# A change to a kernel

A Trainium2 kernel in raw Bass. Each change is traced through the code before it is run; then its result is given, and at the end why.

## The reference

~~~python
import numpy as np
import jax
import jax.numpy as jnp
def _softmax(x, axis=-1):
    return jax.nn.softmax(x, axis=axis)
def _gelu(x):
    return jax.nn.gelu(x, approximate=True)
def _silu(x):
    return jax.nn.silu(x)
def _sigmoid(x):
    return jax.nn.sigmoid(x)
def _layernorm(x, axis=-1, eps=1e-05):
    m = jnp.mean(x, axis=axis, keepdims=True)
    v = jnp.var(x, axis=axis, keepdims=True)
    return (x - m) / jnp.sqrt(v + eps)
def _scatter_add(tgt, idx, src, axis=0):
    return tgt.at[idx].add(src)
def _segment_sum(src, seg, n):
    return jax.ops.segment_sum(src, seg, n)
kernel_name = 'mk_lm_tower_d1_tok_ids1024_r4_374486'
def setup_inputs(seed: int=0):
    np.random.seed(seed)
    _w = jnp.asarray
    def _rec_inputs():
        import jax
        import jax.numpy as jnp
        _rk = jax.random.key(seed)
        x = jax.random.randint(jax.random.fold_in(_rk, 1), (16, 512), 0, 12564, jnp.int32)
        return x
    x = _rec_inputs()
    def _L0_tok_setup():
        import jax, jax.numpy as jnp
        import numpy as np
        TOKENS = 50257
        DIMS = 256
        BATCH = 4
        SEQ = 1024
        key = jax.random.key(seed)
        k1, k2 = jax.random.split(key)
        x = jax.random.randint(k1, (BATCH, SEQ), 0, TOKENS, dtype=jnp.int64 if jax.config.jax_enable_x64 else jnp.int32)
        W = jax.random.normal(k2, (DIMS, TOKENS), dtype=jnp.float32) * (1.0 / np.sqrt(TOKENS))
        return {'x': x, 'W': W}
    _L0_tok_all = _L0_tok_setup()
    _L0_tok_in = {k: v for k, v in _L0_tok_all.items() if k in ('W',)}
    del _L0_tok_all
    def _L0_attn_setup():
        import jax, jax.numpy as jnp
        import numpy as np
        B_SZ, T, D_IN, H = (8, 256, 256, 256)
        key = jax.random.key(seed)
        ks = jax.random.split(key, 9)
        lim_u = 1.0 / np.sqrt(D_IN)
        return {'x': jax.random.normal(ks[0], (B_SZ, T, D_IN), dtype=jnp.float32), 'W_u': jax.random.uniform(ks[1], (H, D_IN), jnp.float32, -lim_u, lim_u), 'b_u': jax.random.uniform(ks[2], (H,), jnp.float32, -lim_u, lim_u), 'W_g': jax.random.uniform(ks[3], (H, D_IN), jnp.float32, -lim_u, lim_u), 'b_g': jax.random.uniform(ks[4], (H,), jnp.float32, -lim_u, lim_u), 'A': jnp.eye(H, dtype=jnp.float32) * 0.6, 'Bm': jax.random.normal(ks[5], (H, H), dtype=jnp.float32), 'Cm': jax.random.normal(ks[6], (H, H), dtype=jnp.float32), 'D': jax.random.normal(ks[7], (H,), dtype=jnp.float32)}
    _L0_attn_all = _L0_attn_setup()
    _L0_attn_in = {k: v for k, v in _L0_attn_all.items() if k in ('W_u', 'b_u', 'W_g', 'b_g', 'A', 'Bm', 'Cm', 'D')}
    del _L0_attn_all
    def _L0_ffn_setup():
        import jax, jax.numpy as jnp
        import numpy as np
        DIM = 256
        HIDDEN = 768
        SCALE = 1.0 / 127.0
        def _dequant(w_int, dtype):
            return w_int.astype(dtype) * jnp.asarray(SCALE, dtype)
        key = jax.random.key(seed)
        k_x, k_g, k_u, k_d = jax.random.split(key, 4)
        x = jax.random.normal(k_x, (4, 512, DIM), dtype=jnp.float32)
        w_gate = jax.random.randint(k_g, (HIDDEN, DIM), -127, 128, dtype=jnp.int32)
        w_up = jax.random.randint(k_u, (HIDDEN, DIM), -127, 128, dtype=jnp.int32)
        w_down = jax.random.randint(k_d, (DIM, HIDDEN), -127, 128, dtype=jnp.int32)
        return {'x': x, 'w_gate': w_gate, 'w_up': w_up, 'w_down': w_down}
    _L0_ffn_all = _L0_ffn_setup()
    _L0_ffn_in = {k: v for k, v in _L0_ffn_all.items() if k in ('w_gate', 'w_up', 'w_down')}
    del _L0_ffn_all
    return {'x': x, 'L0_tok_W': _L0_tok_in['W'], 'L0_attn_W_u': _L0_attn_in['W_u'], 'L0_attn_b_u': _L0_attn_in['b_u'], 'L0_attn_W_g': _L0_attn_in['W_g'], 'L0_attn_b_g': _L0_attn_in['b_g'], 'L0_attn_A': _L0_attn_in['A'], 'L0_attn_Bm': _L0_attn_in['Bm'], 'L0_attn_Cm': _L0_attn_in['Cm'], 'L0_attn_D': _L0_attn_in['D'], 'L0_ffn_w_gate': _L0_ffn_in['w_gate'], 'L0_ffn_w_up': _L0_ffn_in['w_up'], 'L0_ffn_w_down': _L0_ffn_in['w_down']}
def reference(x, L0_tok_W, L0_attn_W_u, L0_attn_b_u, L0_attn_W_g, L0_attn_b_g, L0_attn_A, L0_attn_Bm, L0_attn_Cm, L0_attn_D, L0_ffn_w_gate, L0_ffn_w_up, L0_ffn_w_down):
    import jax
    import jax.numpy as jnp
    def _L0_tok_ref(x, W):
        import jax, jax.numpy as jnp
        import numpy as np
        TOKENS = 50257
        DIMS = 256
        BATCH = 4
        SEQ = 1024
        return jnp.take(W.T, x, axis=0)
    def _L0_attn_ref(x, W_u, b_u, W_g, b_g, A, Bm, Cm, D):
        import jax, jax.numpy as jnp
        import numpy as np
        B_SZ, T, D_IN, H = (8, 256, 256, 256)
        u = jax.nn.gelu(jnp.einsum('btd,hd->bth', x, W_u) + b_u, approximate=False) * jax.nn.sigmoid(jnp.einsum('btd,hd->bth', x, W_g) + b_g)
        uB = jnp.einsum('btd,hd->tbh', u, Bm)
        def step(s, uB_t):
            s = s @ A.T + uB_t
            y = s @ Cm.T + D
            return (s, y)
        s0 = jnp.zeros((x.shape[0], A.shape[0]), dtype=x.dtype)
        _, ys = jax.lax.scan(step, s0, uB)
        return jnp.transpose(ys, (1, 0, 2))
    def _L0_ffn_ref(x, w_gate, w_up, w_down):
        import jax, jax.numpy as jnp
        import numpy as np
        DIM = 256
        HIDDEN = 768
        SCALE = 1.0 / 127.0
        def _dequant(w_int, dtype):
            return w_int.astype(dtype) * jnp.asarray(SCALE, dtype)
        wg = _dequant(w_gate, x.dtype)
        wu = _dequant(w_up, x.dtype)
        wd = _dequant(w_down, x.dtype)
        gate = jnp.einsum('bsd,hd->bsh', x, wg)
        up = jnp.einsum('bsd,hd->bsh', x, wu)
        h = jax.nn.silu(gate) * up
        return jnp.einsum('bsh,dh->bsd', h, wd)
    h = _L0_tok_ref(x, L0_tok_W)
    h = h + _L0_attn_ref(_layernorm(h, axis=-1), L0_attn_W_u, L0_attn_b_u, L0_attn_W_g, L0_attn_b_g, L0_attn_A, L0_attn_Bm, L0_attn_Cm, L0_attn_D)
    h = h + _L0_ffn_ref(_layernorm(h, axis=-1), L0_ffn_w_gate, L0_ffn_w_up, L0_ffn_w_down)
    return h
_drawn_inputs = setup_inputs
def setup_inputs(seed=0):
    import zlib
    import numpy as np
    out = dict(_drawn_inputs(seed))
    spreads = {}
    factors = {}
    for name, (base, spread) in spreads.items():
        noise = np.random.default_rng([zlib.crc32(name.encode()), seed]).standard_normal(out[name].shape)
        drawn = base * np.exp(spread * noise) if base else spread * noise
        out[name] = jnp.asarray(drawn.astype(out[name].dtype))
    for name, factor in factors.items():
        out[name] = (out[name] * factor).astype(out[name].dtype)
    return out
~~~

## The kernel

This version passes the check below. Parts that the changes do not touch are left out, as marked.

~~~python
from contextlib import ExitStack
import concourse.bass as bass
from concourse import mybir
F32 = mybir.dt.float32
F32R = mybir.dt.float32r
I32 = mybir.dt.int32
ALU = mybir.AluOpType
ACT = mybir.ActivationFunctionType
P = 128
BATCH, SEQ, DIM = 16, 512, 256
STEPS = 16
CHUNKS = SEQ // STEPS
COLS = BATCH * CHUNKS
GROUPS = COLS // P
KD = DIM // P
HIDDEN = 768
KH = HIDDEN // P
INNER = 4
OUTER = CHUNKS // INNER
FF_PARTS = 6
HI, LO = 0, 1
SCALE = 1.0 / 127.0
EPS = 1e-5
SPLIT = ((HI, HI), (HI, LO), (LO, HI))
H_SLOTS = 3
def build(nc, x, table, wu, bu, wg, bg, a_t, a_n, bm, cm, d, w_gate, w_up, w_down, out):
    ctx = ExitStack()
    phase1 = ExitStack()
    phase2 = ExitStack()
    with ctx:
        def sb(name, shape, dt, stack=ctx):
            return stack.enter_context(nc.sbuf_tensor(name, shape, dt))
        def sem(name):
            return ctx.enter_context(nc.semaphore(name))
        hres = sb("hres", [P, STEPS * GROUPS, DIM], F32)
        w_ff = sb("w_ff", [P, 2, FF_PARTS * HIDDEN], F32R)
        xn = sb("xn", [P, GROUPS, DIM], F32)
        xT = sb("xT", [P, 2, KD, COLS], F32R)
        sT = sb("sT", [P, 2, KD, COLS], F32R)
        split12 = sb("split12", [P, 12 * DIM], F32R)
        work8 = sb("work8", [P, 4, COLS], F32)
        ident = sb("ident", [P, P], F32)
        bias = sb("bias", [P, 2, KD], F32)
        bn = sb("bn", [P, GROUPS, 6], F32)
# ... lines 45 to 48 left out
        lo_max = sb("lo_max", [P, FF_PARTS + 1], F32)
        lo_all = sb("lo_all", [P, 1], F32)
        wide = sb("wide", [P, 1], I32)
        m16 = sb("m16", [P, KD, DIM], F32)
        w_gu = w_ff[:, :, 0:4 * HIDDEN].rearrange("p s (k n) -> p s k n", k=KD)
        w_dn = w_ff[:, :, 4 * HIDDEN:].rearrange("p s (k n) -> p s k n", k=KH)
        an = split12[:, 0:4 * DIM].rearrange("p (s k n) -> p s k n", s=2, k=KD)
        ct = split12[:, 4 * DIM:8 * DIM].rearrange("p (s k n) -> p s k n", s=2, k=KD)
        hT = split12[:, :].rearrange("p (m s n) -> p m s n", m=H_SLOTS, s=2)
        s_end = work8[:, 0:2, :]
        start = work8[:, 2:4, :]
        ends_i = s_end.rearrange("p k (bq i) -> p k i bq", i=INNER)
# ... lines 61 to 66 left out
        hid = work8[:, 2:4, :]
        raw = sb("raw", [P, 6, KD, DIM], F32, phase1)
        w1 = sb("w1", [P, 4, 2, KD, DIM], F32R, phase1)
        stage = sb("stage", [P, 2, GROUPS, DIM], F32, phase1)
        idx_t = sb("idx_t", [P, 2, GROUPS], I32, phase1)
        idx = sb("idx", [P, GROUPS, STEPS], I32, phase1)
        d_row = sb("d_row", [P, DIM], F32, phase1)
        acts = sb("acts", [P, 4, COLS], F32, phase1)
# ... lines 75 to 81 left out
        raw_dn = raw[:, 0:3, :, :].rearrange("p a k n -> p (a k) n").bitcast(I32)
        at, wut, wgt, bt = 0, 1, 2, 3
        phase1.close()
        hm = sb("hm", [P, STEPS, 2, KD, DIM], F32R, phase2)
        phase2.close()
        xt_ps = ctx.enter_context(nc.psum_tensor("xt_ps", [P, 2, COLS], F32))
        up_ps = ctx.enter_context(nc.psum_tensor("up_ps", [P, 4, COLS], F32))
        st_ps = ctx.enter_context(nc.psum_tensor("st_ps", [P, 2, COLS], F32))
# ... lines 90 to 93 left out
        gathered = [sem("gathered0"), sem("gathered1")]
# ... lines 95 to 111 left out
        lomax_set = sem("lomax_set")
        loall_set = sem("loall_set")
        wide_set = sem("wide_set")
# ... lines 115 to 133 left out
        hmhi_set = sem("hmhi_set")
        hmlo_set = sem("hmlo_set")
        starthi_set = sem("starthi_set")
        startlo_set = sem("startlo_set")
        corr_done = sem("corr_done")
        h2_set = sem("h2_set")
# ... lines 140 to 142 left out
        hhi_set = sem("hhi_set")
        hlo_set = sem("hlo_set")
# ... lines 145 to 149 left out
        def inside(t, first, end):
            return first <= t < end if isinstance(t, int) else True
        carrier = {e.engine: e.alloc_register("wait_carrier") for e in (nc.vector, nc.gpsimd)}
        def wait_alone(eng, semaphore, count):
            if not isinstance(count, int):
                eng.reg_add(carrier[eng.engine], count, 0)
                count = carrier[eng.engine]
            eng.wait_ge(const_set, 2)
            eng.wait_ge(semaphore, count)
# ... lines 159 to 161 left out
        def _(sp):
            sp.dma_start(idx[:, :, :], x.rearrange("(g p j) -> p g j", p=P, j=STEPS)).then_inc(ld_idx, 16)
            def load(n, w, loaded):
                sp.dma_start(raw[:, n, :, :], w.rearrange("(k p) n -> p k n", p=P)).then_inc(loaded, 16)
            load(0, a_t, ld_a)
            load(1, a_n, ld_a)
            load(2, wu, ld_ug)
            load(3, wg, ld_ug)
            sp.dma_start(d_row[:, :], d.partition_broadcast(P)).then_inc(ld_small, 16)
            with nc.allow_non_contiguous_dma("two vectors of 256 values"):
                sp.dma_start(bias[:, 0, :], bu.rearrange("(k p) -> p k", p=P)).then_inc(ld_small, 16)
                sp.dma_start(bias[:, 1, :], bg.rearrange("(k p) -> p k", p=P)).then_inc(ld_small, 16)
            load(4, bm, ld_w)
            load(5, cm, ld_w)
            sp.dma_start(raw_gu[:, :, :], w_gate.rearrange("(k p) n -> p k n", p=P)).then_inc(ld_gu, 16)
            sp.wait_ge(whi_set, 6)
            sp.wait_ge(wlo_set, 6)
            sp.wait_ge(pow_done, 2)
            sp.dma_start(raw_dn, w_down.rearrange("(k p) n -> p k n", p=P)).then_inc(ld_dn, 16)
            sp.wait_ge(fflo_set, 1)
            sp.dma_start(raw_gu[:, :, :], w_up.rearrange("(k p) n -> p k n", p=P)).then_inc(ld_gu, 16)
            with sp.Fori(0, STEPS) as j:
                sp.wait_ge(out_set, 2 * j + 2)
                sp.dma_start(out_v[:, :, j, :], tiles(j)).then_inc(stored, 16)
            sp.wait_ge(stored, 16 * STEPS)
        @block.gpsimd
        def _(pool):
# ... lines 189 to 194 left out
            def gather(j, p):
                pool.tensor_copy(idx_t[:, p, :], idx[:, :, j]).then_inc(idx_set, 1)
                wait_alone(pool, idx_set, j + 1)
                for g in range(GROUPS):
                    pool.indirect_dma_start(
                        out=stage[:, p, g, :], out_offset=None, in_=table,
                        in_offset=bass.IndirectOffsetOnAxis(ap=idx_t[:, p, g:g + 1], axis=0),
                    ).then_inc(gathered[p], 16)
            def rstd_of(n):
                wait_alone(pool, mv_set, n + 1)
                pool.tensor_scalar(var_eps[:, :], mv[:, :, 1], EPS, None, ALU.add).then_inc(eps_set, 1)
                pool.wait_ge(eps_set, n + 1)
                pool.tensor_tensor(rstd[:, :], var_eps[:, :], neg_half[:, :], ALU.pow).then_inc(rstd_set, 1)
            gather(0, 0)
            gather(1, 1)
            pool.wait_ge(ld_small, 48)
            def tile_in(j, p, n_even, more):
                pool.wait_ge(gathered[p], (n_even + 1) * GROUPS * 16)
                pool.sem_inc(rows_in, 1)
                pool.tensor_tensor(tiles(j), stage[:, p, :, :],
                                   d_row[:, None, :].to_broadcast([P, GROUPS, DIM]), ALU.add).then_inc(hres_set, 1)
                rstd_of(j)
                if more:
# ... lines 218 to 225 left out
            pool.wait_ge(ld_gu, 16)
            pool.tensor_copy(w_gu[:, HI, :, 0:HIDDEN], raw_gu[:, :, :]).then_inc(ffhi_set, 1)
            pool.wait_ge(ld_dn, 16)
            pool.tensor_copy(w_dn[:, HI, :, :], raw_dn).then_inc(ffhi_set, 1)
            pool.wait_ge(ld_gu, 32)
            pool.tensor_copy(w_gu[:, HI, :, HIDDEN:], raw_gu[:, :, :]).then_inc(ffhi_set, 1)
            pool.wait_ge(lomax_set, FF_PARTS + 1)
            pool.partition_all_reduce(lo_all[:, :], lo_max[:, FF_PARTS:], P, bass.bass_isa.ReduceOp.max).then_inc(loall_set, 1)
            def hid_lo(j, m):
                pool.wait_ge(hhi_set, KH * j + m + 1)
                pool.tensor_tensor(hT[:, m % H_SLOTS, LO, :], hid[:, m % 2, :],
                                   hT[:, m % H_SLOTS, HI, :].bitcast(F32), ALU.subtract).then_inc(hlo_set, 1)
            rstd_of(STEPS)
            def tile_ff(j, more):
                for m in range(KH):
                    hid_lo(j, m)
                    if m == 2 and more:
                        rstd_of(STEPS + j + 1)
            with pool.Fori(0, STEPS - 1) as j:
                tile_ff(j, True)
            tile_ff(STEPS - 1, False)
        @block.tensor
        def _(pe):
            def product(ps, w, m, r, first=True, last=True):
                n = 0
                for k in range(KD):
                    for ws, rs in SPLIT:
                        mm = pe.matmul(ps, w[:, ws, k, m * P:(m + 1) * P], r[:, rs, k, :],
                                       start=first and n == 0, stop=last and n == KD * len(SPLIT) - 1)
                        n += 1
                return mm
            def transposes(n):
                pe.wait_ge(xn_set, n + 1)
                for k in range(KD):
                    for g in range(GROUPS):
                        t = pe.transpose(xt_ps[:, k, g * P:(g + 1) * P], xn[:, g, k * P:(k + 1) * P], ident[:, :])
                    t.then_inc(xt_done, 1)
            def tokens(w, r, done):
                for b in range(2):
                    for g in range(2):
                        n = 0
                        for k in range(KD):
                            for ws, rs in SPLIT:
                                c = (2 * b + g) * P
                                mm = pe.matmul(tok_ps[:, b, g, :], w[:, ws, k, c:c + P], r[:, rs, k, :],
                                               start=n == 0, stop=n == KD * len(SPLIT) - 1)
                                n += 1
                    mm.then_inc(done, 1)
            def power(r, banks):
                if r == 0:
                    pe.wait_ge(ld_a, 32)
                else:
                    pe.wait_ge(pow_set, 2 * r)
                flipped, plain = powers_of_a[r]
                for side in range(2 if r < 5 else 1):
                    w, moving = (plain, flipped) if side == 0 else (flipped, plain)
                    for m in range(KD):
                        for k in range(KD):
                            mm = pe.matmul(banks[:, side, m * DIM:(m + 1) * DIM],
                                           w[:, k, m * P:(m + 1) * P], moving[:, k, :], start=k == 0, stop=k == KD - 1)
                    mm.then_inc(pow_done, 1)
            def ug(j, m):
                pe.wait_ge(xlo_set, 2 * j + 2)
                if inside(j, 1, STEPS):
                    pe.wait_ge(act_set, 2 * j + m - 1)
                product(up_ps[:, 2 * m, :], w1[:, wut], m, xT)
                product(up_ps[:, 2 * m + 1, :], w1[:, wgt], m, xT).then_inc(ug_done, 1)
            def states(j):
                pe.wait_ge(vlo_set, 2 * j + 2)
# ... lines 295 to 299 left out
                for m in range(KD):
                    mm = product(st_ps[:, m, :], w1[:, bt], m, vT, last=not inside(j, 1, STEPS))
                    if not inside(j, 1, STEPS):
                        mm.then_inc(s_done, 1)
                if not inside(j, 1, STEPS):
                    return
                mm.then_inc(bv_done, 1)
                for m in range(KD):
                    product(st_ps[:, m, :], w1[:, at], m, sT, first=False).then_inc(s_done, 1)
            def outputs(j):
                pe.wait_ge(slo_set, 2 * j + 2)
                pe.wait_ge(xlo_set, min(2 * (j + 3), 2 * STEPS) if isinstance(j, int) else 2 * (j + 3))
                if inside(j, 1, STEPS):
                    pe.wait_ge(y_added, 2 * j)
                tokens(sT, ct, y_done)
            def step(j):
                if inside(j, 0, STEPS - 1):
                    ug(j + 1, 0)
                if inside(j, 1, STEPS):
                    outputs(j - 1)
                if inside(j, 0, STEPS - 1):
                    ug(j + 1, 1)
                if inside(j, 0, STEPS - 2):
                    if inside(j, 1, STEPS):
                        pe.wait_ge(y_added, 2 * j)
                    else:
                        pe.wait_ge(xlo_set, 4)
                    transposes(j + 2)
                states(j)
            power(0, st_ps)
            pe.wait_ge(ident_set, 1)
            transposes(0)
            power(1, st_ps)
            pe.wait_ge(wlo_set, 2)
            ug(0, 0)
            ug(0, 1)
# ... lines 336 to 344 left out
            step(STEPS - 1)
            power(5, up_ps[:, 2:4, :])
            outputs(STEPS - 1)
            def hm_product(j, r):
                for m in range(KD):
                    mm = product(up_ps[:, 0, m * DIM:(m + 1) * DIM], an, m, r)
                mm.then_inc(hm_done, 1)
            def hm_next(j):
                pe.wait_ge(hmlo_set, j)
                hm_product(j, hm[:, j - 1])
            def boundary(matrix, state, cols, count):
                pe.wait_ge(start_set, count)
                for m in range(KD):
                    for k in range(KD):
                        mm = pe.matmul(st_ps[:, 0, m * cols:(m + 1) * cols], matrix[:, k, m * P:(m + 1) * P],
                                       state(k), start=k == 0, stop=k == KD - 1)
                mm.then_inc(bst_done, 1)
            hm_product(0, ct)
            with pe.Fori(1, INNER) as i:
                boundary(m16, lambda k: start_i[:, k, i, :], BATCH * OUTER, i)
                hm_next(i)
            pe.wait_ge(pow_set, 11)
            with pe.Fori(1, OUTER - 1) as q:
                boundary(m64, lambda k: start_q[:, k, q, :], BATCH, q + INNER)
                hm_next(q + INNER - 1)
            with pe.Fori(0, INNER - 1) as i:
                boundary(m16, lambda k: start_i[:, k, i, :], BATCH * OUTER, i + OUTER + INNER - 1)
                hm_next(i + INNER + OUTER - 2)
            hm_left = INNER + OUTER - 2 + INNER - 1
            def corrections(j):
                tokens(sT, hm[:, j], corr_done)
            def phase_2(lo_weights):
                parts = ((HI, HI), (HI, LO), (LO, HI)) if lo_weights else ((HI, HI), (HI, LO))
                def gate_up(j, m):
                    if m == 0:
                        pe.wait_ge(xlo_set, 2 * (j + STEPS) + 2)
                    if m >= 2 or inside(j, 1, STEPS):
                        pe.wait_ge(hid_set, KH * j + m - 1)
                    for side in range(2):
                        n = 0
                        for k in range(KD):
                            for ws, rs in parts:
                                c = side * HIDDEN + m * P
                                mm = pe.matmul(up_ps[:, 2 * (m % 2) + side, :], w_gu[:, ws, k, c:c + P],
                                               xT[:, rs, k, :], start=n == 0, stop=n == KD * len(parts) - 1)
                                n += 1
                    mm.then_inc(gu_done, 1)
                def down(j, m):
                    pe.wait_ge(hlo_set, KH * j + m + 1)
                    if m == 0 and inside(j, 1, STEPS):
                        pe.wait_ge(out_set, 2 * j)
                    for g in range(GROUPS):
                        for n, (ws, hs) in enumerate(parts):
                            mm = pe.matmul(dn_ps[:, g // 2, g % 2, :],
                                           hT[:, m % H_SLOTS, hs, g * P:(g + 1) * P], w_dn[:, ws, m, :],
                                           start=m == 0 and g % 2 == 0 and n == 0,
                                           stop=m == KH - 1 and n == len(parts) - 1, skip_group_check=True)
                    mm.then_inc(dn_done, 1)
                def step_2(j):
                    gate_up(j, 0)
                    if inside(j, 1, STEPS):
                        down(j - 1, KH - 1)
                    gate_up(j, 1)
                    if inside(j, 0, STEPS - 1):
                        corrections(j + 1)
                    gate_up(j, 2)
                    down(j, 0)
                    gate_up(j, 3)
                    down(j, 1)
                    gate_up(j, 4)
                    down(j, 2)
                    gate_up(j, 5)
                    if inside(j, 0, STEPS - 1):
                        transposes(STEPS + j + 1)
                    down(j, 3)
                    down(j, 4)
                step_2(0)
                with pe.Fori(1, STEPS - 1) as j:
                    step_2(j)
                step_2(STEPS - 1)
                down(STEPS - 1, KH - 1)
            pe.wait_ge(startlo_set, 2)
            pe.wait_ge(y_added, 2 * STEPS)
            corrections(0)
            with pe.Fori(hm_left, STEPS) as j:
                hm_next(j)
            pe.wait_ge(hmlo_set, STEPS)
            pe.wait_ge(h2_set, 2)
            transposes(STEPS)
            pe.wait_ge(wide_set, 1)
            pe.wait_ge(fflo_set, 3)
            is_wide = pe.value_load(wide[0:1, 0:1], min_val=0, max_val=1)
# ... lines 437 to 441 left out
        def _(act):
            def w_hi(dst, n):
                act.activation(dst[:, HI], raw[:, n, :, :], ACT.Copy).then_inc(whi_set, 1)
            act.preload_act_table(ACT.Gelu)
            act.wait_ge(ld_ug, 32)
# ... lines 447 to 454 left out
            def x_hi(n):
                for k in range(KD):
                    act.wait_ge(xt_done, 2 * n + k + 1)
                    act.activation(xT[:, HI, k, :], xt_ps[:, k, :], ACT.Copy).then_inc(xhi_set, 1)
            def gates(j, m):
                act.wait_ge(ug_done, 2 * j + m + 1)
# ... lines 461 to 465 left out
            def v_hi(j):
# ... lines 467 to 471 left out
                for m in range(KD):
                    act.wait_ge(v_set, 2 * j + m + 1)
                    act.activation(vT[:, HI, m, :], v[:, m, :], ACT.Copy).then_inc(vhi_set, 1)
            def s_hi(j):
                act.wait_ge(s_done, 2 * j + 2)
                for m in range(KD):
                    act.activation(sT[:, HI, m, :], st_ps[:, m, :], ACT.Copy).then_inc(shi_set, 1)
            def step(j):
                if inside(j, 0, STEPS - 1):
                    gates(j + 1, 0)
                    gates(j + 1, 1)
                if inside(j, 0, STEPS - 2):
                    x_hi(j + 2)
                if inside(j, 0, STEPS - 1):
                    v_hi(j + 1)
                s_hi(j)
# ... lines 488 to 498 left out
            for m in range(KD):
                act.wait_ge(slo_set, 2 * STEPS - 1 + m)
                act.activation(s_end[:, m, :], st_ps[:, m, :], ACT.Copy).then_inc(send_set, 1)
            def hm_hi(j):
                act.wait_ge(hm_done, j + 1)
                act.activation(hm[:, j, HI, :, :], up_ps[:, 0, :], ACT.Copy).then_inc(hmhi_set, 1)
            act.preload_act_table(ACT.Silu)
            hm_left = 2 * (INNER - 1) + OUTER - 1
            with act.Fori(0, hm_left) as j:
                hm_hi(j)
            act.wait_ge(start_set, 2 * INNER + OUTER - 2)
            act.wait_ge(y_done, 2 * STEPS)
            act.wait_ge(zero_set, 1)
            for k in range(KD):
                act.activation(sT[:, HI, k, :], start[:, k, :], ACT.Copy).then_inc(starthi_set, 1)
            with act.Fori(hm_left, STEPS) as j:
                hm_hi(j)
            def silu_of(j, m):
                act.wait_ge(gu_done, KH * j + m + 1)
                if m >= 2 or inside(j, 1, STEPS):
                    act.wait_ge(hid_set, KH * j + m - 1)
                act.activation(silu[:, m % 2, :], up_ps[:, 2 * (m % 2), :], ACT.Silu,
                               scale=SCALE).then_inc(silu_set, 1)
            def hid_hi(j, m):
                act.wait_ge(hid_set, KH * j + m + 1)
                if m >= H_SLOTS or inside(j, 1, STEPS):
                    act.wait_ge(dn_done, KH * j + m + 1 - H_SLOTS)
                act.activation(hT[:, m % H_SLOTS, HI, :], hid[:, m % 2, :], ACT.Copy).then_inc(hhi_set, 1)
            def step_2(j):
                for m in range(KH):
                    silu_of(j, m)
                    if m:
                        hid_hi(j, m - 1)
                if inside(j, 0, STEPS - 1):
                    x_hi(STEPS + j + 1)
                hid_hi(j, KH - 1)
            x_hi(STEPS)
            step_2(0)
            with act.Fori(1, STEPS - 1) as j:
                step_2(j)
            step_2(STEPS - 1)
        @block.vector
        def _(dve):
            w_order = (2, 3, 0, 1, 4, 5)
            def w_lo(dst, n):
                dve.wait_ge(whi_set, w_order.index(n) + 1)
                dve.tensor_tensor(dst[:, LO], raw[:, n, :, :], dst[:, HI].bitcast(F32),
                                  ALU.subtract).then_inc(wlo_set, 1)
            def norm_stats(n, src):
                if src is stage:
                    wait_alone(dve, rows_in, n + 1)
                for g in range(GROUPS):
                    rows = stage[:, n % 2, g, :] if src is stage else hres[:, (n - STEPS) * GROUPS + g, :]
                    last = dve.bn_stats(bn[:, g, :], rows)
                last.then_inc(bn_set, 1)
                wait_alone(dve, bn_set, n + 1)
                for g in range(GROUPS):
                    last = dve.bn_aggr(mv[:, g, :], bn[:, g, :])
                last.then_inc(mv_set, 1)
            def norm_apply(n, src):
                dve.wait_ge(rstd_set, n + 1)
                if not (isinstance(n, int) and n == 0):
                    dve.wait_ge(xt_done, 2 * n)
                for g in range(GROUPS):
                    rows = stage[:, n % 2, g, :] if src is stage else hres[:, (n - STEPS) * GROUPS + g, :]
                    last = dve.tensor_scalar(xn[:, g, :], rows, mv[:, g, 0:1], rstd[:, g:g + 1],
                                             ALU.subtract, ALU.mult)
                last.then_inc(xn_set, 1)
            def x_lo(n):
                for k in range(KD):
                    dve.wait_ge(xhi_set, 2 * n + k + 1)
                    dve.tensor_tensor(xT[:, LO, k, :], xt_ps[:, k, :], xT[:, HI, k, :].bitcast(F32),
                                      ALU.subtract).then_inc(xlo_set, 1)
            def gate(j, m):
                dve.wait_ge(act_set, 2 * j + m + 1)
# ... lines 574 to 577 left out
            def v_lo(j):
                for m in range(KD):
                    dve.wait_ge(vhi_set, 2 * j + m + 1)
                    dve.tensor_tensor(vT[:, LO, m, :], v[:, m, :], vT[:, HI, m, :].bitcast(F32),
                                      ALU.subtract).then_inc(vlo_set, 1)
            def s_lo(j):
                for m in range(KD):
                    dve.wait_ge(shi_set, 2 * j + m + 1)
                    dve.tensor_tensor(sT[:, LO, m, :], st_ps[:, m, :], sT[:, HI, m, :].bitcast(F32),
                                      ALU.subtract).then_inc(slo_set, 1)
            def add_tokens(j, done, added):
                for b in range(2):
                    dve.wait_ge(done, 2 * j + b + 1)
                    half = hres[:, bass.ds(j * GROUPS + 2 * b, 2), :]
                    dve.scalar_tensor_tensor(out=half, in0=tok_ps[:, b, :, :], scalar=0.5, in1=half,
                                             op0=ALU.mult, op1=ALU.add).then_inc(added, 1)
            def step(j):
                if inside(j, 0, STEPS - 1):
                    gate(j + 1, 0)
                if inside(j, 1, STEPS):
                    add_tokens(j - 1, y_done, y_added)
                if inside(j, 0, STEPS - 1):
                    gate(j + 1, 1)
                if inside(j, 0, STEPS - 3):
                    norm_stats(j + 3, stage)
                if inside(j, 0, STEPS - 2):
                    x_lo(j + 2)
                if inside(j, 0, STEPS - 1):
                    v_lo(j + 1)
                s_lo(j)
                if inside(j, 0, STEPS - 3):
                    norm_apply(j + 3, stage)
            def powers(r, banks):
                for side in range(2 if r < 5 else 1):
                    dve.wait_ge(pow_done, 2 * r + side + 1)
                    dve.tensor_copy(powers_of_a[r + 1][side], banks[:, side, :].rearrange("p (k n) -> p k n", k=KD)
                                    ).then_inc(pow_set, 1)
            w_lo(w1[:, wut], 2)
            w_lo(w1[:, wgt], 3)
            norm_stats(0, stage)
            powers(0, st_ps)
            norm_apply(0, stage)
            w_lo(w1[:, at], 0)
            w_lo(an, 1)
            dve.wait_ge(ld_small, 48)
            dve.tensor_scalar(bias[:, 1, :], bias[:, 1, :], 0.5, None, ALU.mult).then_inc(bias_set, 1)
            x_lo(0)
            norm_stats(1, stage)
# ... lines 626 to 642 left out
            dve.tensor_tensor(w_gu[:, LO, :, 0:HIDDEN], raw_gu[:, :, :], w_gu[:, HI, :, 0:HIDDEN].bitcast(F32),
                              ALU.subtract).then_inc(fflo_set, 1)
            step(STEPS - 2)
            dve.wait_ge(ffhi_set, 2)
            dve.tensor_tensor(w_dn[:, LO, :, :], raw_dn, w_dn[:, HI, :, :].bitcast(F32),
                              ALU.subtract).then_inc(fflo_set, 1)
            dve.wait_ge(ffhi_set, 3)
            dve.tensor_tensor(w_gu[:, LO, :, HIDDEN:], raw_gu[:, :, :], w_gu[:, HI, :, HIDDEN:].bitcast(F32),
                              ALU.subtract).then_inc(fflo_set, 1)
            powers(4, up_ps[:, 0:2, :])
            step(STEPS - 1)
            powers(5, up_ps[:, 2:4, :])
            dve.memset(start_q[:, :, 0, :], 0.0).then_inc(zero_set, 1)
            dve.wait_ge(send_set, 2)
            dve.tensor_copy(start_i[:, :, 1, :], ends_i[:, :, 0, :]).then_inc(start_set, 1)
            def boundary(dst, end, cols, count):
                dve.wait_ge(bst_done, count)
                dve.tensor_tensor(dst, st_ps[:, 0, 0:KD * cols].rearrange("p (k c) -> p k c", k=KD), end,
                                  ALU.add).then_inc(start_set, 1)
            def hm_lo(j):
                dve.wait_ge(hmhi_set, j + 1)
                dve.tensor_tensor(hm[:, j, LO, :, :], up_ps[:, 0, :].rearrange("p (k n) -> p k n", k=KD),
                                  hm[:, j, HI, :, :].bitcast(F32), ALU.subtract).then_inc(hmlo_set, 1)
            hm_lo(0)
            with dve.Fori(1, INNER - 1) as i:
                boundary(start_i[:, :, i + 1, :], ends_i[:, :, i, :], BATCH * OUTER, i)
                hm_lo(i)
            boundary(group_end, ends_i[:, :, INNER - 1, :], BATCH * OUTER, INNER - 1)
            dve.wait_ge(start_set, INNER)
            dve.tensor_copy(start_q[:, :, 1, :], group_end_q[:, :, 0, :]).then_inc(start_set, 1)
            hm_lo(INNER - 1)
            add_tokens(STEPS - 1, y_done, y_added)
            dve.wait_ge(fflo_set, 3)
            with dve.Fori(1, OUTER - 1) as q:
                boundary(start_q[:, :, q + 1, :], group_end_q[:, :, q, :], BATCH, q + INNER - 1)
                hm_lo(q + INNER - 1)
                dve.tensor_reduce(lo_max[:, bass.ds(q - 1, 1)],
                                  w_ff[:, LO, bass.ds((q - 1) * HIDDEN, HIDDEN)].bitcast(F32),
                                  mybir.AxisListType.X, ALU.max, apply_absolute_value=True).then_inc(lomax_set, 1)
            with dve.Fori(0, INNER - 1) as i:
                boundary(start_i[:, :, i + 1, :], ends_i[:, :, i, :], BATCH * OUTER, i + INNER + OUTER - 2)
                hm_lo(i + INNER + OUTER - 2)
            hm_left = 2 * (INNER - 1) + OUTER - 1
            dve.wait_ge(lomax_set, FF_PARTS)
            dve.tensor_reduce(lo_max[:, FF_PARTS:], lo_max[:, 0:FF_PARTS], mybir.AxisListType.X,
                              ALU.max).then_inc(lomax_set, 1)
            for k in range(KD):
                dve.wait_ge(starthi_set, k + 1)
                dve.tensor_tensor(sT[:, LO, k, :], start[:, k, :], sT[:, HI, k, :].bitcast(F32),
                                  ALU.subtract).then_inc(startlo_set, 1)
            dve.wait_ge(loall_set, 1)
            dve.tensor_scalar(wide[:, :], lo_all[:, :], 0.0, None, ALU.is_gt).then_inc(wide_set, 1)
            def hid_mul(j, m):
                dve.wait_ge(silu_set, KH * j + m + 1)
                if m >= 2 or inside(j, 1, STEPS):
                    dve.wait_ge(hlo_set, KH * j + m - 1)
                dve.tensor_tensor(hid[:, m % 2, :], up_ps[:, 2 * (m % 2) + 1, :], silu[:, m % 2, :],
                                  ALU.mult).then_inc(hid_set, 1)
            def add_down(j):
                dve.wait_ge(dn_done, KH * (j + 1))
                for b in range(2):
                    half = hres[:, bass.ds(j * GROUPS + 2 * b, 2), :]
                    dve.scalar_tensor_tensor(out=half, in0=dn_ps[:, b, :, :], scalar=SCALE * SCALE, in1=half,
                                             op0=ALU.mult, op1=ALU.add).then_inc(out_set, 1)
            def corrected(j):
                add_tokens(j, corr_done, h2_set)
                wait_alone(dve, h2_set, 2 * j + 2)
                norm_stats(STEPS + j, hres)
            def step_2(j):
                hid_mul(j, 0)
                if inside(j, 1, STEPS):
                    add_down(j - 1)
                hid_mul(j, 1)
                hid_mul(j, 2)
                if inside(j, 0, STEPS - 1):
                    corrected(j + 1)
                hid_mul(j, 3)
                hid_mul(j, 4)
                if inside(j, 0, STEPS - 1):
                    norm_apply(STEPS + j + 1, hres)
                hid_mul(j, 5)
                if inside(j, 0, STEPS - 1):
                    x_lo(STEPS + j + 1)
            corrected(0)
            hm_lo(hm_left)
            norm_apply(STEPS, hres)
            with dve.Fori(hm_left + 1, STEPS) as j:
                hm_lo(j)
            x_lo(STEPS)
            step_2(0)
            with dve.Fori(1, STEPS - 1) as j:
                step_2(j)
            step_2(STEPS - 1)
            add_down(STEPS - 1)
def kernel(**inputs):
    import numpy as np
# ... lines 739 to 752 left out
    args = [nc.dram_tensor(k, val.shape, mybir.dt.from_np(val.dtype), kind="ExternalInput").ap()
            for k, val in arrays.items()]
    out = nc.dram_tensor("out", (BATCH * SEQ, DIM), F32, kind="ExternalOutput").ap()
# ... lines 756 to 759 left out
~~~

## The check

Each version is built for the chip and then run in the instruction-level simulator with its race detector on. The run must end, and the outputs must be finite and agree with the reference within bounds. A version can fail by a data race, a semaphore race, a deadlock, NaN or inf, wrong values, a read of memory that it has not written, or a refusal by the build. The simulator fills memory that was never written with NaN and refuses most reads of bytes that still belong to an earlier tile. The race detector takes semaphore waits and drains, with what follows from them, as order. Queue order serves between TensorE's matmuls and transposes, except in the row-tile case below; on another engine it does not order a compute instruction's write after an earlier compute instruction's read, whatever the distance. It also counts as data races, when nothing orders them, two engines on one PSUM bank and 32-partition quadrant, reads included; two matmuls from different row tiles of one tiling mode into one bank and quadrant; and two Pool instructions in which different Q7 cores both read or both write the same 16 partitions, the cores being counted from each operand's start partition. A wait on an engine's compute instruction covers its earlier compute instructions. Most reads of SBUF or PSUM bytes last written under another tensor's name are refused, padding included.

## Change 1, to the kernel above

~~~diff
--- before.py
+++ after.py
@@ -82,7 +82,7 @@
         raw_dn = raw[:, 0:3, :, :].rearrange("p a k n -> p (a k) n").bitcast(I32)
         at, wut, wgt, bt = 0, 1, 2, 3
         phase1.close()
-        hm = sb("hm", [P, STEPS, 2, KD, DIM], F32R, phase2)
+        hm = sb("hm", [P, 2, 2, KD, DIM], F32R, phase2)
         phase2.close()
         xt_ps = ctx.enter_context(nc.psum_tensor("xt_ps", [P, 2, COLS], F32))
         up_ps = ctx.enter_context(nc.psum_tensor("up_ps", [P, 4, COLS], F32))
@@ -231,19 +231,8 @@
             pool.tensor_copy(w_gu[:, HI, :, HIDDEN:], raw_gu[:, :, :]).then_inc(ffhi_set, 1)
             pool.wait_ge(lomax_set, FF_PARTS + 1)
             pool.partition_all_reduce(lo_all[:, :], lo_max[:, FF_PARTS:], P, bass.bass_isa.ReduceOp.max).then_inc(loall_set, 1)
-            def hid_lo(j, m):
-                pool.wait_ge(hhi_set, KH * j + m + 1)
-                pool.tensor_tensor(hT[:, m % H_SLOTS, LO, :], hid[:, m % 2, :],
-                                   hT[:, m % H_SLOTS, HI, :].bitcast(F32), ALU.subtract).then_inc(hlo_set, 1)
-            rstd_of(STEPS)
-            def tile_ff(j, more):
-                for m in range(KH):
-                    hid_lo(j, m)
-                    if m == 2 and more:
-                        rstd_of(STEPS + j + 1)
-            with pool.Fori(0, STEPS - 1) as j:
-                tile_ff(j, True)
-            tile_ff(STEPS - 1, False)
+            with pool.Fori(STEPS, 2 * STEPS) as n:
+                rstd_of(n)
         @block.tensor
         def _(pe):
             def product(ps, w, m, r, first=True, last=True):
@@ -327,9 +316,9 @@
                     transposes(j + 2)
                 states(j)
             power(0, st_ps)
+            power(1, st_ps)
             pe.wait_ge(ident_set, 1)
             transposes(0)
-            power(1, st_ps)
             pe.wait_ge(wlo_set, 2)
             ug(0, 0)
             ug(0, 1)
@@ -345,13 +334,10 @@
             step(STEPS - 1)
             power(5, up_ps[:, 2:4, :])
             outputs(STEPS - 1)
-            def hm_product(j, r):
+            def hm_product(j, ps, r):
                 for m in range(KD):
-                    mm = product(up_ps[:, 0, m * DIM:(m + 1) * DIM], an, m, r)
+                    mm = product(ps[:, m * DIM:(m + 1) * DIM], an, m, r)
                 mm.then_inc(hm_done, 1)
-            def hm_next(j):
-                pe.wait_ge(hmlo_set, j)
-                hm_product(j, hm[:, j - 1])
             def boundary(matrix, state, cols, count):
                 pe.wait_ge(start_set, count)
                 for m in range(KD):
@@ -359,20 +345,18 @@
                         mm = pe.matmul(st_ps[:, 0, m * cols:(m + 1) * cols], matrix[:, k, m * P:(m + 1) * P],
                                        state(k), start=k == 0, stop=k == KD - 1)
                 mm.then_inc(bst_done, 1)
-            hm_product(0, ct)
+            hm_product(0, up_ps[:, 0, :], ct)
             with pe.Fori(1, INNER) as i:
                 boundary(m16, lambda k: start_i[:, k, i, :], BATCH * OUTER, i)
-                hm_next(i)
+            pe.wait_ge(hmlo_set, 1)
+            hm_product(1, up_ps[:, 1, :], hm[:, 0])
             pe.wait_ge(pow_set, 11)
             with pe.Fori(1, OUTER - 1) as q:
                 boundary(m64, lambda k: start_q[:, k, q, :], BATCH, q + INNER)
-                hm_next(q + INNER - 1)
             with pe.Fori(0, INNER - 1) as i:
                 boundary(m16, lambda k: start_i[:, k, i, :], BATCH * OUTER, i + OUTER + INNER - 1)
-                hm_next(i + INNER + OUTER - 2)
-            hm_left = INNER + OUTER - 2 + INNER - 1
             def corrections(j):
-                tokens(sT, hm[:, j], corr_done)
+                tokens(sT, hm[:, j % 2], corr_done)
             def phase_2(lo_weights):
                 parts = ((HI, HI), (HI, LO), (LO, HI)) if lo_weights else ((HI, HI), (HI, LO))
                 def gate_up(j, m):
@@ -411,24 +395,28 @@
                     down(j, 0)
                     gate_up(j, 3)
                     down(j, 1)
+                    if inside(j, 0, STEPS - 2):
+                        pe.wait_ge(h2_set, 2 * j + 4)
+                        hm_product(j + 2, xt_ps[:, 0, :], hm[:, (j + 1) % 2])
                     gate_up(j, 4)
                     down(j, 2)
                     gate_up(j, 5)
+                    if inside(j, 0, STEPS - 2):
+                        pe.wait_ge(hmlo_set, j + 3)
                     if inside(j, 0, STEPS - 1):
                         transposes(STEPS + j + 1)
                     down(j, 3)
                     down(j, 4)
                 step_2(0)
-                with pe.Fori(1, STEPS - 1) as j:
+                with pe.Fori(1, STEPS - 2) as j:
                     step_2(j)
+                step_2(STEPS - 2)
                 step_2(STEPS - 1)
                 down(STEPS - 1, KH - 1)
             pe.wait_ge(startlo_set, 2)
             pe.wait_ge(y_added, 2 * STEPS)
             corrections(0)
-            with pe.Fori(hm_left, STEPS) as j:
-                hm_next(j)
-            pe.wait_ge(hmlo_set, STEPS)
+            pe.wait_ge(hmlo_set, 2)
             pe.wait_ge(h2_set, 2)
             transposes(STEPS)
             pe.wait_ge(wide_set, 1)
@@ -499,20 +487,17 @@
             for m in range(KD):
                 act.wait_ge(slo_set, 2 * STEPS - 1 + m)
                 act.activation(s_end[:, m, :], st_ps[:, m, :], ACT.Copy).then_inc(send_set, 1)
-            def hm_hi(j):
+            def hm_hi(j, ps):
                 act.wait_ge(hm_done, j + 1)
-                act.activation(hm[:, j, HI, :, :], up_ps[:, 0, :], ACT.Copy).then_inc(hmhi_set, 1)
+                act.activation(hm[:, j % 2, HI, :, :], ps, ACT.Copy).then_inc(hmhi_set, 1)
             act.preload_act_table(ACT.Silu)
-            hm_left = 2 * (INNER - 1) + OUTER - 1
-            with act.Fori(0, hm_left) as j:
-                hm_hi(j)
+            hm_hi(0, up_ps[:, 0, :])
+            hm_hi(1, up_ps[:, 1, :])
             act.wait_ge(start_set, 2 * INNER + OUTER - 2)
             act.wait_ge(y_done, 2 * STEPS)
             act.wait_ge(zero_set, 1)
             for k in range(KD):
                 act.activation(sT[:, HI, k, :], start[:, k, :], ACT.Copy).then_inc(starthi_set, 1)
-            with act.Fori(hm_left, STEPS) as j:
-                hm_hi(j)
             def silu_of(j, m):
                 act.wait_ge(gu_done, KH * j + m + 1)
                 if m >= 2 or inside(j, 1, STEPS):
@@ -526,6 +511,8 @@
                 act.activation(hT[:, m % H_SLOTS, HI, :], hid[:, m % 2, :], ACT.Copy).then_inc(hhi_set, 1)
             def step_2(j):
                 for m in range(KH):
+                    if m == 4 and inside(j, 0, STEPS - 2):
+                        hm_hi(j + 2, xt_ps[:, 0, :])
                     silu_of(j, m)
                     if m:
                         hid_hi(j, m - 1)
@@ -534,8 +521,9 @@
                 hid_hi(j, KH - 1)
             x_hi(STEPS)
             step_2(0)
-            with act.Fori(1, STEPS - 1) as j:
+            with act.Fori(1, STEPS - 2) as j:
                 step_2(j)
+            step_2(STEPS - 2)
             step_2(STEPS - 1)
         @block.vector
         def _(dve):
@@ -545,7 +533,9 @@
                 dve.tensor_tensor(dst[:, LO], raw[:, n, :, :], dst[:, HI].bitcast(F32),
                                   ALU.subtract).then_inc(wlo_set, 1)
             def norm_stats(n, src):
-                if src is stage:
+                if isinstance(n, int) and n < 2:
+                    dve.wait_ge(gathered[n], GROUPS * 16)
+                elif src is stage:
                     wait_alone(dve, rows_in, n + 1)
                 for g in range(GROUPS):
                     rows = stage[:, n % 2, g, :] if src is stage else hres[:, (n - STEPS) * GROUPS + g, :]
@@ -607,15 +597,16 @@
                 s_lo(j)
                 if inside(j, 0, STEPS - 3):
                     norm_apply(j + 3, stage)
-            def powers(r, banks):
-                for side in range(2 if r < 5 else 1):
+            def powers(r, banks, sides=(0, 1)):
+                for side in sides:
                     dve.wait_ge(pow_done, 2 * r + side + 1)
                     dve.tensor_copy(powers_of_a[r + 1][side], banks[:, side, :].rearrange("p (k n) -> p k n", k=KD)
                                     ).then_inc(pow_set, 1)
             w_lo(w1[:, wut], 2)
             w_lo(w1[:, wgt], 3)
+            powers(0, st_ps, (0,))
             norm_stats(0, stage)
-            powers(0, st_ps)
+            powers(0, st_ps, (1,))
             norm_apply(0, stage)
             w_lo(w1[:, at], 0)
             w_lo(an, 1)
@@ -651,7 +642,7 @@
                               ALU.subtract).then_inc(fflo_set, 1)
             powers(4, up_ps[:, 0:2, :])
             step(STEPS - 1)
-            powers(5, up_ps[:, 2:4, :])
+            powers(5, up_ps[:, 2:4, :], (0,))
             dve.memset(start_q[:, :, 0, :], 0.0).then_inc(zero_set, 1)
             dve.wait_ge(send_set, 2)
             dve.tensor_copy(start_i[:, :, 1, :], ends_i[:, :, 0, :]).then_inc(start_set, 1)
@@ -659,39 +650,37 @@
                 dve.wait_ge(bst_done, count)
                 dve.tensor_tensor(dst, st_ps[:, 0, 0:KD * cols].rearrange("p (k c) -> p k c", k=KD), end,
                                   ALU.add).then_inc(start_set, 1)
-            def hm_lo(j):
+            def hm_lo(j, ps):
                 dve.wait_ge(hmhi_set, j + 1)
-                dve.tensor_tensor(hm[:, j, LO, :, :], up_ps[:, 0, :].rearrange("p (k n) -> p k n", k=KD),
-                                  hm[:, j, HI, :, :].bitcast(F32), ALU.subtract).then_inc(hmlo_set, 1)
-            hm_lo(0)
+                dve.tensor_tensor(hm[:, j % 2, LO, :, :], ps.rearrange("p (k n) -> p k n", k=KD),
+                                  hm[:, j % 2, HI, :, :].bitcast(F32), ALU.subtract).then_inc(hmlo_set, 1)
             with dve.Fori(1, INNER - 1) as i:
                 boundary(start_i[:, :, i + 1, :], ends_i[:, :, i, :], BATCH * OUTER, i)
-                hm_lo(i)
+            hm_lo(0, up_ps[:, 0, :])
             boundary(group_end, ends_i[:, :, INNER - 1, :], BATCH * OUTER, INNER - 1)
             dve.wait_ge(start_set, INNER)
             dve.tensor_copy(start_q[:, :, 1, :], group_end_q[:, :, 0, :]).then_inc(start_set, 1)
-            hm_lo(INNER - 1)
             add_tokens(STEPS - 1, y_done, y_added)
+            hm_lo(1, up_ps[:, 1, :])
             dve.wait_ge(fflo_set, 3)
             with dve.Fori(1, OUTER - 1) as q:
                 boundary(start_q[:, :, q + 1, :], group_end_q[:, :, q, :], BATCH, q + INNER - 1)
-                hm_lo(q + INNER - 1)
                 dve.tensor_reduce(lo_max[:, bass.ds(q - 1, 1)],
                                   w_ff[:, LO, bass.ds((q - 1) * HIDDEN, HIDDEN)].bitcast(F32),
                                   mybir.AxisListType.X, ALU.max, apply_absolute_value=True).then_inc(lomax_set, 1)
             with dve.Fori(0, INNER - 1) as i:
                 boundary(start_i[:, :, i + 1, :], ends_i[:, :, i, :], BATCH * OUTER, i + INNER + OUTER - 2)
-                hm_lo(i + INNER + OUTER - 2)
-            hm_left = 2 * (INNER - 1) + OUTER - 1
-            dve.wait_ge(lomax_set, FF_PARTS)
-            dve.tensor_reduce(lo_max[:, FF_PARTS:], lo_max[:, 0:FF_PARTS], mybir.AxisListType.X,
-                              ALU.max).then_inc(lomax_set, 1)
             for k in range(KD):
                 dve.wait_ge(starthi_set, k + 1)
                 dve.tensor_tensor(sT[:, LO, k, :], start[:, k, :], sT[:, HI, k, :].bitcast(F32),
                                   ALU.subtract).then_inc(startlo_set, 1)
-            dve.wait_ge(loall_set, 1)
-            dve.tensor_scalar(wide[:, :], lo_all[:, :], 0.0, None, ALU.is_gt).then_inc(wide_set, 1)
+            dve.wait_ge(lomax_set, FF_PARTS)
+            dve.tensor_reduce(lo_max[:, FF_PARTS:], lo_max[:, 0:FF_PARTS], mybir.AxisListType.X,
+                              ALU.max).then_inc(lomax_set, 1)
+            def hid_lo(j, m):
+                dve.wait_ge(hhi_set, KH * j + m + 1)
+                dve.tensor_tensor(hT[:, m % H_SLOTS, LO, :], hid[:, m % 2, :],
+                                  hT[:, m % H_SLOTS, HI, :].bitcast(F32), ALU.subtract).then_inc(hlo_set, 1)
             def hid_mul(j, m):
                 dve.wait_ge(silu_set, KH * j + m + 1)
                 if m >= 2 or inside(j, 1, STEPS):
@@ -712,26 +701,27 @@
                 hid_mul(j, 0)
                 if inside(j, 1, STEPS):
                     add_down(j - 1)
-                hid_mul(j, 1)
-                hid_mul(j, 2)
-                if inside(j, 0, STEPS - 1):
-                    corrected(j + 1)
-                hid_mul(j, 3)
-                hid_mul(j, 4)
-                if inside(j, 0, STEPS - 1):
-                    norm_apply(STEPS + j + 1, hres)
-                hid_mul(j, 5)
+                for m in range(1, KH):
+                    hid_mul(j, m)
+                    hid_lo(j, m - 1)
+                    if m == 2 and inside(j, 0, STEPS - 1):
+                        corrected(j + 1)
+                    if m == 3 and inside(j, 0, STEPS - 2):
+                        hm_lo(j + 2, xt_ps[:, 0, :])
+                    if m == 4 and inside(j, 0, STEPS - 1):
+                        norm_apply(STEPS + j + 1, hres)
                 if inside(j, 0, STEPS - 1):
                     x_lo(STEPS + j + 1)
+                hid_lo(j, KH - 1)
             corrected(0)
-            hm_lo(hm_left)
+            dve.wait_ge(loall_set, 1)
+            dve.tensor_scalar(wide[:, :], lo_all[:, :], 0.0, None, ALU.is_gt).then_inc(wide_set, 1)
             norm_apply(STEPS, hres)
-            with dve.Fori(hm_left + 1, STEPS) as j:
-                hm_lo(j)
             x_lo(STEPS)
             step_2(0)
-            with dve.Fori(1, STEPS - 1) as j:
+            with dve.Fori(1, STEPS - 2) as j:
                 step_2(j)
+            step_2(STEPS - 2)
             step_2(STEPS - 1)
             add_down(STEPS - 1)
 def kernel(**inputs):
~~~

### Trace

1. The diff, in order:
 - `hm` shrinks from 16 slots to 2 (8 KiB instead of 64 KiB a partition).
 - Pool loses `hid_lo` and keeps a loop of `rstd_of(n)`, n = 16..31.
 - PE moves `power(1, st_ps)` before `transposes(0)`. `hm_product` takes a PSUM argument. Slots 0 and 1 are made in `up_ps` banks 0 and 1.
 - PE `corrections` uses `hm[:, j % 2]`. `step_2` makes slot j+2 in `xt_ps[:, 0, :]` after `down(j, 1)`.
 - ACT: `hm_hi(j, ps)` twice early, then at m == 4 of `step_2`.
 - DVE: `norm_stats` for n < 2 waits on `gathered`; `powers` takes `sides`; `hm_lo` moves; `hid_lo` arrives; `wide` is computed later. The steady loops now stop at STEPS - 2.

2. Does the smaller `hm` clash with `raw`, whose bytes it reuses? It covers raw slots 0 to 3. On DVE the last reader of `raw` is among the three `fflo_set` subtractions, issued before `powers(4, ...)`. PE's `power(5)` waits `pow_set` 10, and `hm_product(0)` follows it on PE. ACT writes `hm` after `hm_done` 1, so the reads are behind it. HI and LO are written under the name `hm` before PE reads them. Closed.

3. Does moving `power(1)` block anything? It waits `pow_set` 2. DVE gives these with `powers(0, st_ps, (0,))` and `(1,)`, with `norm_stats(0)` between them. That needs `gathered[0]` at 64, from four gathers issued by Pool without any wait on PE. Both banks are copied out before `power(1)` overwrites them. `powers(5, ..., (0,))` matches the single side of `power(5)`, so `pow_set` ends at 11.

4. Can a later gather meet `dve.wait_ge(gathered[n], GROUPS * 16)`? Four DMAs of 16 give exactly 64, the full count, which the Trainium skill's DMA page requires. The next gather on this semaphore sits under `if more:`, after `rstd_of(j)` in printed order, and that waits `mv_set`, raised by DVE after its own wait. The body of `if more:` is left out and is not judged.

5. Is Pool's loop safe against overwriting `rstd`? Pool's turn for n+1 needs `mv_set` n+2, from `norm_stats(n+1)`. DVE issues that after `norm_apply(n)`, and the wait covers it. `var_eps` follows the same chain through `rstd_set`. `mv` is rewritten only after DVE's own `bn_set` wait, which covers `norm_apply(n)`.

6. `hid_lo` on DVE: `hid_mul(j, m)` waits `hlo_set` 6j+m-1. For j = 1, m = 0 that is 5, met by `hid_lo(0, 4)`; m = 1 needs 6, `hid_lo(0, 5)`. Both are issued earlier. `hid_lo(j, 5)` needs `hhi_set` 6j+6; ACT's `hid_hi(j, 5)` needs `dn_done` 6j+3, from `down(j, 2)`, which PE issues before `transposes`. No cycle there.

7. Could the new hm work in `step_2` deadlock? At j = 0, PE waits `h2_set` 4 after `down(0, 1)`. DVE gives it in `corrected(1)` at m == 2, after `hid_lo(0, 1)`, and `corr_done` comes from `corrections(1)` issued earlier. ACT's `hm_hi(2)` at m == 4 waits `hm_done` 3; DVE's `hm_lo(2)` follows `hmhi_set` 3; PE waits `hmlo_set` 3 before `transposes(17)`. At j = 13, slot 15 is made; at j = 14 and 15 all three engines skip. Counts agree.

8. Slots of `hm`: at j = 0, product 2 reads slot 1 and ACT writes slot 0. Slot 0's readers on PE, `corrections(0)` and `hm_product(1)`, are earlier, and `hm_done` 3 covers them. PSUM bank 0 of `xt_ps`: `x_lo(16)` has finished, since `gate_up(0, 0)` waits `xlo_set` 34. If `tok_ps` aliases it (its definition is left out), the `h2_set` wait covers that read. `transposes` follow `hmlo_set`. Ordered.

9. The other operand of the moved product is `an`. Does it still hold A at that time? `an = split12[:, 0:4 * DIM]` is columns 0 to 1023. `hT = split12[:, :].rearrange("p (m s n) -> p m s n", m=H_SLOTS, s=2)` has n = 3072 / 6 = 512, so `hT` slot 0 is also columns 0 to 1023: HI over `an`'s HI, LO over its LO. Slot 1 lies over `ct`, which only `hm_product(0)` still needs, early.

10. Who writes slot 0 before product 2? `hid_hi(0, 0)` on ACT and `hid_lo(0, 0)` on DVE. PE's `down(0, 0)` waits `hlo_set` 1 and stands before `hm_product(2, ...)`. So `an` certainly holds hid values by then, on every schedule. Before the change every product by `an` ended before phase 2; nothing now restores `an` or moves `hT`.

11. Is it a race instead? The next write of slot 0 is `hid_hi(0, 3)`. ACT's order at m == 4 is `hm_hi(2, ...)`, which waits `hm_done` 3, then `silu_of(0, 4)`, then `hid_hi(0, 3)`. `hid_lo(0, 3)` waits `hhi_set` 4. Both come after the read. Writes and reads are ordered, and the tensor name is `split12` throughout, so no refusal either.

12. Sizes: `hid` uses unscaled `up`. For normalized rows and integer weights of spread about 73, `up` is about 73 * 16 = 1170; silu of a gate near 9 times a unit normal is about 6.5, so hid is about 7600. A contraction of 256 such terms multiplies `hm` by about 1.2e5 where 0.6 was meant.

13. Followed on: hm 2 is about 1e5, hm 3 about 1e10, hm 4 about 1e15, hm 5 about 1e20, hm 6 about 1e25. `corrected(5)` adds start times hm 5 into `hres`, above 1e20, and `bn_stats` and `bn_aggr` square it: above 1e40, beyond fp32's 3.4e38. Variance becomes inf in `mv`. If that inf were let through, `pow` would give 0 and the later rows would be hopelessly wrong.

14. Weighing: synchronisation, slots and banks hold in what is printed. The certain fault is `hm_product(j + 2, ...)` reading `an` after `hT` slot 0 overwrote it. Values are wrong from token 2 of each chunk whose start is not zero, and the growth should overflow around step 5, before outputs can be compared. The forecast is inf on the way, with finite wrong values as second choice.

Verdict before the run: it produces NaN or inf (chance of passing: 3 in 100).

### Result

The version produced NaN or inf.

~~~text
NonfiniteError: bn has 248 nonfinite elements, 32.29166666666667%
~~~

## Trying a fix

Steps 9, 10 and 13 found this: the 248 nonfinite elements of `bn` are statistics of rows inflated by products with a clobbered `an`. A repair can keep `an` intact through phase 2; giving `hT` its own tensor, in space the smaller `hm` freed, leaves every wait unchanged.

~~~diff
--- before.py
+++ after.py
@@ -55,5 +55,4 @@
         an = split12[:, 0:4 * DIM].rearrange("p (s k n) -> p s k n", s=2, k=KD)
         ct = split12[:, 4 * DIM:8 * DIM].rearrange("p (s k n) -> p s k n", s=2, k=KD)
-        hT = split12[:, :].rearrange("p (m s n) -> p m s n", m=H_SLOTS, s=2)
         s_end = work8[:, 0:2, :]
         start = work8[:, 2:4, :]
@@ -84,4 +83,5 @@
         phase1.close()
         hm = sb("hm", [P, 2, 2, KD, DIM], F32R, phase2)
+        hT = sb("hT", [P, H_SLOTS, 2, COLS], F32R, phase2)
         phase2.close()
         xt_ps = ctx.enter_context(nc.psum_tensor("xt_ps", [P, 2, COLS], F32))
~~~

`hT` leaves `split12`, so `an` keeps A for every `hm_product`. `hm` and `hT` take 8 + 12 KiB, inside the 64 KiB that the old `hm` covered. The first `hT` write follows `gu_done` and `hid_set`, hence the last uses of `raw` and `w1` underneath. Remaining risks are a left-out line that names `hT`, and a phase 2 race or value error that the inf hid; the printed waits and counts make both unlikely. Chance of passing: 88 in 100.

The patched version passed the check.

The pass confirms that `an` keeps A and that no printed or left-out line needed the old `hT` view; the patched version was not run on a chip. The patch cures the fault and adds no wait. It gives up 12 KiB a partition of the phase 2 space that the smaller `hm` freed, while printed lines use only the first two thirds of `split12`. Giving `an` its own tensor should also serve, where it fits.

## Why change 1 failed

The rule that decides the case comes from the code: one set of columns holds one value, and the last write before a read supplies it, under whichever view it was made. Before the change every `hm_next` ended before phase 2, behind `pe.wait_ge(hmlo_set, STEPS)`, so no product by `an` followed a write of `hT`. The semaphores fix the order, so a chip would multiply by hid too (not run).

The trace in hindsight. Steps 9 and 10 decided it, and step 11 rightly excludes a race.

Step 13 is off on the place: "Variance becomes inf in `mv`". The nonfinite values reported are in `bn`, the output of `bn_stats`, ahead of `bn_aggr`. They are 32.29 % of a total of 768 = 128 * 6, the size of one group's `bn_stats` output.

The factor of 1.2e5 in step 12 recounts roughly (16 * 7600), but it and the overflow around step 5 are estimates that the message does not confirm.

Step 2 leans on the left-out `raw_gu`, step 4 on the left-out part of `tile_in`, and step 8 on the left-out `tok_ps`. The patched version leaves those lines alone and passed, which settles these doubts for the simulator only. No second fault showed.

To carry over. When a change moves a computation into a later phase, list each operand's bytes, unchanged operands included, and check whether a view of the same tensor is written in that phase before the moved read; a correctly ordered overwrite raises no race.
